# A change to a kernel

A Trainium2 kernel in raw Bass. Each change is traced through the code before it is run; then its result is given, and at the end why.

## The kernel

This version passes the check below. Parts that the changes do not touch are left out, as marked.

~~~python
from contextlib import ExitStack
import concourse.bass as bass
from concourse import mybir
F32 = mybir.dt.float32
F32R = mybir.dt.float32r
BF16 = mybir.dt.bfloat16
I32 = mybir.dt.int32
I16 = mybir.dt.int16
ALU = mybir.AluOpType
ACT = mybir.ActivationFunctionType
AX = mybir.AxisListType
P = 128
LN_EPS = 1e-5
PI = 3.141592653589793
Y0 = (1.0 / (4.0 * PI)) ** 0.5
Y1 = (3.0 / (4.0 * PI)) ** 0.5
REC = 32
C_ONE, C_CUT, C_DIR, C_DST, C_OWN = 20, 21, 22, 25, 26
NF = C_ONE + 1
M_SCALED, M_SA, M_SB, M_VA, M_ALL = 0, 1, 2, 3, 6
N_SUMS = 8
def plan(n_nodes, n_edges):
    nb = -(-n_nodes // P)
    gt = 4
    gsz = gt * P
    groups = (n_edges + nb * (gsz - 1)) // gsz
    groups += 1 - groups % 2
    ep = max(k for k in range(1, P + 1) if n_edges % k == 0)
    return nb, gt, gsz, groups, ep, n_edges // ep
def over_groups(engine, groups, body):
    body(0, 0)
    body(1, 1)
    with engine.Fori(0, (groups - 5) // 2, 1) as i:
        body(2 * i + 2, 0)
        body(2 * i + 3, 1)
    body(groups - 3, 0)
    body(groups - 2, 1)
    body(groups - 1, 0)
def gnn_resnorm(nc, x, src, dst, edge_f, edge_r, edge_w, ws_self, ws_neigh, bs,
                w_in_s, w_in_v, wf1, bf1, w_f2, bf2, w1_s, w1_v, w2_s, w2_v, out):
    N, D = x.shape
    E = src.shape[0]
    LAYERS = ws_self.shape[0]
    C = w_in_s.shape[0]
    K = D // P
    NB, GT, GSZ, G, EP, ET = plan(N, E)
    T = G * GT
    NP = NB * P
    TAIL = N - (NB - 1) * P
    SH = GSZ.bit_length() - 1
    SLICES = [(s, min(s + 512, NP)) for s in range(0, NP, 512)]
    ST = 5
    assert C == P and D == 4 * P and ET % (2 * ST) == 0 and GSZ == 1 << SH and LAYERS == 3
    slots = nc.dram_tensor("edge_slots", (P * T, REC), F32, kind="Internal").ap()
    table = nc.dram_tensor("node_rows", (NP, D), F32, kind="Internal").ap()
    with ExitStack() as ctx:
        def sb(name, shape, dt=F32):
            return ctx.enter_context(nc.sbuf_tensor(name, shape, dt))
        def sem(name):
            return ctx.enter_context(nc.semaphore(name))
        def at(offset, name, shape, dt=F32):
            return nc.alloc_sbuf_tensor_at(name, shape, dt, offset=offset)
        ps = ctx.enter_context(nc.psum_tensor("ps", [P, 8, 512], F32))
        psf = ps[:, :, :].rearrange("p b n -> p (b n)")
        bias = sb("bias", [P, D])
        WIN = sb("WIN", [P, 2, P])
        WF1 = sb("WF1", [P, P], F32R)
        wf1_raw = sb("wf1_raw", [P, P])
        x_in = sb("x_in", [P, 4, D])
        tmp = sb("tmp", [P, 2, 2, D])
# ... lines 71 to 99 left out
        R_AT = -(-nc.sbuf_base // 64) * 64
        R_HT = R_AT + 4 * NB * NP
        R_G = R_HT + 8 * K * NP
        R_WS = R_G + 8 * NB * D
        R_WN = R_WS + 8 * K * D
        R_RAW = R_WN + 8 * K * D
        assert R_RAW + 4 * K * D + 4 * ET <= nc.sbuf_usable_end, (R_RAW + 4 * K * D + 4 * ET, nc.sbuf_usable_end)
        AT = at(R_AT, "AT", [P, NB * NP])
        AT_r = at(R_AT, "AT_r", [P, NB, NP], F32R)
        AT_rounded = AT_r[:, :, :].rearrange("p j n -> p (j n)")
        HT = at(R_HT, "HT", [P, 2, K, NP], F32R)
        GN = at(R_G, "GN", [P, 2, NB, D], F32R)
        Ws = at(R_WS, "Ws", [P, 2, K, D], F32R)
        Wn = at(R_WN, "Wn", [P, 2, K, D], F32R)
        raw = at(R_RAW, "raw", [P, K, D])
# ... lines 115 to 135 left out
        place_lo = ht[:, 13 * ET:14 * ET].bitcast(I32)
        place_hi = ht[:, 14 * ET:15 * ET].bitcast(I32)
        norm = ht[:, 15 * ET:18 * ET]
        SHARE = T // 2
        share = at(R_WS, "share", [P, SHARE * REC])
        oh_dst = at(R_WN, "oh_dst", [P, 4, NP], BF16)
        oh_own = at(R_WN + 8 * NP, "oh_own", [P, 4, P], BF16)
        DH = 5
        deg_hots = at(R_WN, "deg_hots", [EP, DH, NP], BF16)
        degrees = tmp[0:1, :, :, :].rearrange("p a b d -> p (a b d)")[:, 0:NP]
        NC = 1024
        counts_sb = x_in[:, :, :].rearrange("p u n -> p (u n)")
        X = at(R_WN, "X", [P, NB, D])
        XT = at(R_HT + 4 * K * NP, "XT", [P, K, NP])
        TAB = at(R_AT + 4 * K * NP, "TAB", [P, K, NP])
        NA = N_SUMS * P
        agg = at(R_AT, "agg", [P, NB * NA])
        o = R_AT + 4 * NB * NA
        WF = at(o, "WF", [P, 2, 4, P], F32R)
# ... lines 155 to 194 left out
        s = {name: sem(name) for name in (
            "edges_loaded", "x_loaded_0", "x_loaded_1", "x_loaded_2", "x_loaded_3", "weights_loaded",
            "edge_weights_loaded", "raw_loaded", "bias_loaded", "w_hi", "w_split", "pads_written",
            "consts_made", "zeroed", "sort_step", "counts_ready", "blocks_known", "totals_ready", "edge_copied", "norm_sq",
            "norm_ready", "staged", "scattered_0", "scattered_1", "rec_loaded", "rec_split",
            "one_hots", "tile_summed", "block_added", "counts_copied", "counts_added", "deg_hots", "deg_summed", "deg_copied", "deg_ready", "inv_ready",
            "max_ready", "max_turned", "many_ready", "h_turned", "ht_hi", "ht_done", "g_ready", "g_hi",
            "g_done", "dense_ready", "dense_step", "h_ready", "z_ready", "x_turned", "xt_copied", "var_ready", "std_ready", "x1_ready", "table_ready", "table_copied",
            "table_written", "prep", "staged_f", "f_turned", "ft_copied", "hid_ready",
            "hid_abs", "hid_exp", "hid_ln", "hid_done", "w_ready", "msg_ready", "dot_step", "dot_begun", "act_turns", "hid_full", "hid_hi", "vb_hi", "vb_lo", "rec_hi",
            "va_ready", "edges_summed", "agg_added", "agg_zeroed", "filter_prep", "idx_copied",
# ... lines 206 to 208 left out
        block = ctx.enter_context(nc.Block())
        def atleast(eng, semaphore, value):
            if not isinstance(value, int) or value > 0:
                eng.wait_ge(semaphore, value)
        class Chain:
            def __init__(self, eng, semaphore):
                self.eng, self.semaphore, self.n = eng, semaphore, 0
            def __call__(self, instruction):
                instruction.then_inc(self.semaphore, 1)
                self.n += 1
                self.eng.wait_ge(self.semaphore, self.n)
        PREPARED = 11
        SORTED = 24
        HALVES = ET // ST
        @block.sync
        def _(sp):
# ... lines 225 to 228 left out
            sp.dma_start(f_raw, edge_f.rearrange("(p t) c -> p (t c)", p=EP)).then_inc(s["edges_loaded"], 16)
            sp.dma_start(raw[:, :, :], ws_neigh[0, :, :].rearrange("(k p) n -> p k n", p=P)).then_inc(s["raw_loaded"], 16)
            def load_x(b, load):
                n = P if b < NB - 1 else TAIL
                sp.dma_start(x_in[0:n, load % 4, :], x[b * P:b * P + n, :]).then_inc(s[f"x_loaded_{load % 4}"], 16)
            for b in range(4):
                load_x(b, b)
# ... lines 236 to 238 left out
            for i in range(4):
                sp.dma_start(slot_rows[:, i * n:(i + 1) * n], pads[:, :]).then_inc(s["pads_written"], 16)
            sp.wait_ge(s["zeroed"], 3)
            for buf, w in ((WIN[:, 0, :], w_in_s), (WIN[:, 1, :], w_in_v), *((wf1_raw[q:q + NF - 1, :], wf1) for q in range(0, P, 32)),
                           *((wf1_raw[q + NF - 1:q + NF, :], bf1.rearrange("(a f) -> a f", a=1))
                             for q in range(0, P, 32))):
                sp.dma_start(buf, w).then_inc(s["weights_loaded"], 16)
            sp.dma_start(bias[:, :], bs[0:1, :].to_broadcast([P, D])).then_inc(s["bias_loaded"], 16)
            for b in range(4, NB):
                sp.wait_ge(s["h_turned"], b - 3)
                load_x(b, b)
            sp.wait_ge(s["w_split"], 1)
            sp.dma_start(raw[:, :, :], ws_self[0, :, :].rearrange("(k p) n -> p k n", p=P)).then_inc(s["raw_loaded"], 16)
            sp.wait_ge(s["scattered_0"], 16 * ST * (HALVES // 2))
            sp.wait_ge(s["scattered_1"], 16 * ST * (HALVES // 2))
            for i in range(2):
                sp.wait_ge(s["rec_split"], 2 * i)
                sp.dma_start(share[:, :], slot_rows[:, i * SHARE * REC:(i + 1) * SHARE * REC]).then_inc(s["rec_loaded"], 16)
            with sp.Fori(0, LAYERS - 1, 1) as i:
                for u, w in ((0, ws_neigh), (1, ws_self)):
                    sp.wait_ge(s["w_split"], 2 * i + 2 + u)
                    sp.dma_start(raw[:, :, :], w[bass.ds(i + 1, 1), :, :].rearrange("a (k p) n -> p (a k) n", p=P)
                                 ).then_inc(s["raw_loaded"], 16)
                sp.wait_ge(s["dense_step"], 2 * NB * i + 2 * NB)
                sp.dma_start(bias[:, :], bs[bass.ds(i + 1, 1), :].to_broadcast([P, D])).then_inc(s["bias_loaded"], 16)
            for b in range(4):
                load_x(b, NB + b)
            for b in range(4, NB):
                sp.wait_ge(s["z_ready"], b - 3)
                load_x(b, NB + b)
            sp.wait_ge(s["dense_ready"], LAYERS * NB)
            for buf, w in ((rec[:, :], slot_rows), (wf2_raw[:, :], w_f2),
                           (W1[:, 0, :, :], w1_s.rearrange("(f u) c -> f u c", u=2)),
                           (W1[:, 1, :, :], w1_v.rearrange("(f u) c -> f u c", u=2)),
                           (W2[:, 0, :], w2_s), (W2[:, 1, :], w2_v)):
                sp.dma_start(buf, w).then_inc(s["edge_weights_loaded"], 16)
            sp.wait_ge(s["z_ready"], NB)
            sp.dma_start(bf_raw, bf2[0:4 * P].rearrange("(a f) -> a f", a=1).to_broadcast([3, 4 * P])
                         ).then_inc(s["edge_weights_loaded"], 16)
# ... lines 278 to 287 left out
        def _(pool):
# ... lines 289 to 305 left out
            with pool.Fori(0, HALVES // 2, 1) as i:
                for h in range(2):
                    pool.wait_ge(s["staged"], 4 * i + 2 * h + 2)
                    pool.sem_inc(s["turns"], 1)
                    for k in range(ST):
# ... lines 311 to 316 left out
            def add_counts(g, h, counts):
                pool.wait_ge(s["counts_copied"], g + 1)
                atleast(pool, s["counts_added"], g)
                pool.sem_inc(s["turns"], 1)
                b = nc.gpsimd.value_load(group_block[0:1, bass.ds(g, 1)], min_val=0, max_val=NB - 1)
                a = counts[:, bass.ds(b * NP, NC)]
                pool.tensor_tensor(a, a.bitcast(F32), counts_sb[:, h * NC:(h + 1) * NC], ALU.add).then_inc(s["counts_added"], 1)
            too_many = nc.gpsimd.value_load(many[0:1, 0:1], min_val=0, max_val=1)
            with pool.If(too_many):
                over_groups(pool, G, lambda g, h: add_counts(g, h, AT))
            with pool.Else():
                over_groups(pool, G, lambda g, h: add_counts(g, h, AT_rounded))
            pool.wait_ge(s["rec_split"], 5)
            def copy_index(g, h):
                atleast(pool, s["msg_ready"], 16 * (g - 1))
                pool.tensor_copy(gather_idx[:, h, :], dst_idx[:, bass.ds(g * GT, GT)]).then_inc(s["idx_copied"], 1)
                pool.wait_ge(s["idx_copied"], g + 1)
                pool.sem_inc(s["turns"], 1)
            def gather(h, k):
                pool.indirect_dma_start(
                    out=rows[:, h, k, :], out_offset=None, in_=table[:, :],
                    in_offset=bass.IndirectOffsetOnAxis(ap=gather_idx[:, h, k:k + 1], axis=0),
                ).then_inc(gathered[h][k], 16)
# ... lines 340 to 356 left out
            def split_features(g):
                pool.tensor_tensor(rec_f[:, :, 2:4, 0:NF],
                                   rec[:, bass.ds(g * GT * REC, GT * REC)].rearrange("p (k u c) -> p k u c", u=1, c=REC)
                                   [:, :, :, 0:NF].to_broadcast([P, GT, 2, NF]),
                                   rec_hi[:, :, :].rearrange("p k (u c) -> p k u c", u=1).bitcast(F32)
                                   .to_broadcast([P, GT, 2, NF]), ALU.subtract).then_inc(s["staged_f"], 1)
            def split_hidden(g, h):
                pool.wait_ge(s["hid_hi"], g + 1)
                pool.tensor_tensor(hid[:, h, 1, :], h_full, hid[:, h, 0, :].bitcast(F32), ALU.subtract
                                   ).then_inc(s["hid_done"], 1)
# ... lines 367 to 380 left out
        def _(act):
            act.preload_act_table_set("natural_log_exp_and_others")
            er = E_rec.rearrange("p (t c) -> p t c", c=REC)
            act.wait_ge(s["edges_loaded"], 80)
            act.activation(er[:, :, C_DST], dst_i, ACT.Copy).then_inc(s["edge_copied"], 1)
            act.activation(er[:, :, C_CUT], w_raw, ACT.Copy).then_inc(s["edge_copied"], 1)
            act.activation(er[:, :, 0:20], f_raw.rearrange("p (t c) -> p t c", c=20), ACT.Copy).then_inc(s["edge_copied"], 1)
            act.wait_ge(s["norm_sq"], 1)
            act.activation(norm[:, 0:ET], norm[:, ET:2 * ET], ACT.Sqrt).then_inc(s["norm_ready"], 1)
            act.preload_act_table_set("natural_log_exp_and_others")
            def w_hi(w, n):
                act.wait_ge(s["raw_loaded"], 16 * (n + 1))
                act.activation(w[:, 0, :, :], raw[:, :, :], ACT.Copy).then_inc(s["w_hi"], 1)
            def ht_hi(b, done):
                act.wait_ge(s["h_turned"], done + 1)
                act.activation(HT[:, 0, :, b * P:(b + 1) * P], ps[:, b % 2, :].rearrange("p (k n) -> p k n", k=K),
                               ACT.Copy).then_inc(s["ht_hi"], 1)
            def g_hi(b, done):
                act.wait_ge(s["g_ready"], done + 1)
                act.activation(GN[:, 0, b, :], ps[:, 2 + b % 2, :], ACT.Copy).then_inc(s["g_hi"], 1)
            w_hi(Wn, 0)
            act.wait_ge(s["sort_step"], SORTED)
            for b in range(NB):
                ht_hi(b, b)
                g_hi(b, b)
            act.wait_ge(s["deg_summed"], ET)
            act.activation(degrees, psf[0:1, 2048:2048 + NP], ACT.Copy).then_inc(s["deg_copied"], 1)
            def copy_counts(g, h):
                act.wait_ge(s["tile_summed"], GT * (g + 1))
                atleast(act, s["counts_added"], g - 1)
                act.activation(counts_sb[:, h * NC:(h + 1) * NC], psf[:, 1536 * h:1536 * h + NC], ACT.Copy
                               ).then_inc(s["counts_copied"], 1)
            act.wait_ge(s["rec_split"], 5)
            w_hi(Ws, 1)
            over_groups(act, G, copy_counts)
            act.wait_ge(s["tile_summed"], T)
            with act.Fori(0, LAYERS - 1, 1) as i:
                w_hi(Wn, 2 * i + 2)
                for b in range(NB):
                    act.wait_ge(s["dense_step"], 2 * NB * i + 2 * b + 2)
                    act.activation(tmp[:, b % 2, 0, :], tmp[:, b % 2, 1, :], ACT.Relu).then_inc(s["h_ready"], 1)
                    if b >= 1:
                        ht_hi(b - 1, NB * i + NB + b - 1)
                ht_hi(NB - 1, NB * i + 2 * NB - 1)
                w_hi(Ws, 2 * i + 3)
                for b in range(NB):
                    g_hi(b, NB * i + NB + b)
            act.wait_ge(s["var_ready"], 1)
            act.activation(rstd[:, 1, :], rstd[:, 0, :], ACT.Sqrt).then_inc(s["std_ready"], 1)
            act.preload_act_table_set("natural_log_exp_and_others")
            def stage_features(g):
                atleast(act, s["f_turned"], g)
                atleast(act, s["staged_f"], g)
                act.activation(rec_hi[:, :, :],
                               rec[:, bass.ds(g * GT * REC, GT * REC)].rearrange("p (k c) -> p k c", c=REC)[:, :, 0:NF],
                               ACT.Copy).then_inc(s["rec_hi"], 1)
                act.wait_ge(s["rec_hi"], 2 * g + 1)
                act.activation(rec_f[:, :, 0:2, 0:NF], rec_hi[:, :, :].rearrange("p k (u c) -> p k u c", u=1)
                               .bitcast(F32).to_broadcast([P, GT, 2, NF]), ACT.Copy).then_inc(s["rec_hi"], 1)
# ... lines 440 to 453 left out
            def copy_features(g):
                act.wait_ge(s["f_turned"], g + 1)
                atleast(act, s["hid_ready"], g)
                act.activation(f_t, ps[:, 0, :], ACT.Copy).then_inc(s["ft_copied"], 1)
            def hid_1(g):
                act.wait_ge(s["hid_ready"], g + 1)
                act.activation(h_abs, ps[:, 1, :].rearrange("p (u f) -> p u f", f=P), ACT.Abs).then_inc(s["hid_abs"], 1)
                act.wait_ge(s["hid_abs"], g + 1)
                act.activation(h_exp.rearrange("p (u f) -> p u f", f=P), h_abs, ACT.Exp, scale=-1.0).then_inc(s["hid_exp"], 1)
            def hid_2(g):
                act.wait_ge(s["hid_exp"], g + 1)
                act.activation(h_ln, h_exp, ACT.Ln, bias=half[:, :], scale=0.5).then_inc(s["hid_ln"], 1)
            def hid_hi(g, h):
                act.wait_ge(s["hid_full"], g + 1)
                atleast(act, s["w_ready"], GT * (g - 1))
                act.activation(hid[:, h, 0, :], h_full, ACT.Copy).then_inc(s["hid_hi"], 1)
            def gathered_all(g, h):
                return 16 * (g // 2 + 1) if isinstance(g, int) else 8 * g + (16 if h == 0 else 8)
            def begin_dot(g, h, k):
                n = g * GT + k
                act.wait_ge(gathered[h][k], gathered_all(g, h))
                act.sem_inc(s["act_turns"], 1)
                act.activation(dots[:, k, 0, :], rows[:, h, k, P:2 * P], ACT.Copy,
                               scale=rec[:, bass.ds(n * REC + C_DIR, 1)]).then_inc(s["dot_begun"], 1)
            def direct(g, h, k):
                n = g * GT + k
                act.wait_ge(s["msg_ready"], 4 * n + 2)
                act.activation(vb_hi[:, k, :, :], vb[:, k, :, :], ACT.Copy).then_inc(s["vb_hi"], 1)
                for i in range(3):
                    act.activation(msg[:, k, M_VA + i, :], msg[:, k, M_SCALED, :], ACT.Copy,
                                   scale=rec[:, bass.ds(n * REC + C_DIR + i, 1)]).then_inc(s["va_ready"], 1)
# ... lines 485 to 516 left out
            def copy_agg(b):
                act.wait_ge(s["agg_turned"], b + 1)
                if b >= 2:
                    act.wait_ge(s["s_ready"], b - 1)
                for u in range(2):
                    act.activation(agg_t[:, b % 2, 4 * u:4 * u + 4, :],
                                   ps[:, u, :].rearrange("p (m n) -> p m n", m=4), ACT.Copy).then_inc(s["agg_copied"], 1)
# ... lines 524 to 542 left out
        def _(dve):
# ... lines 544 to 603 left out
            assert step.n == SORTED
            def w_lo(w, n):
                dve.wait_ge(s["w_hi"], n + 1)
                v.tensor_tensor(w[:, 1, :, :], raw[:, :, :], w[:, 0, :, :].bitcast(F32), ALU.subtract).then_inc(s["w_split"], 1)
            def ht_lo(b, u, done):
                dve.wait_ge(s["ht_hi"], done + 1)
                v.tensor_tensor(HT[:, 1, :, bass.ds(b * P, P)], ps[:, u, :].rearrange("p (k n) -> p k n", k=K),
                                HT[:, 0, :, bass.ds(b * P, P)].bitcast(F32), ALU.subtract).then_inc(s["ht_done"], 1)
            def g_lo(b, u, done):
                dve.wait_ge(s["g_hi"], done + 1)
                v.tensor_tensor(GN[:, 1, bass.ds(b, 1), :], ps[:, 2 + u:3 + u, :],
                                GN[:, 0, bass.ds(b, 1), :].bitcast(F32), ALU.subtract).then_inc(s["g_done"], 1)
            def stage_edges(i, h):
                atleast(dve, s[f"scattered_{h}"], 16 * ST * i)
                v.tensor_copy(stage[:, h, :, :].rearrange("p k c -> p (k c)"),
                              E_rec[:, bass.ds((i * 2 + h) * (ST * REC), ST * REC)]).then_inc(s["staged"], 1)
                v.tensor_copy(stage_idx[:, h, :], row_i[:, bass.ds((i * 2 + h) * ST, ST)]).then_inc(s["staged"], 1)
            stage_edges(0, 0)
            stage_edges(0, 1)
            w_lo(Wn, 0)
            with v.Fori(0, NB // 2, 1) as i:
                for h in range(2):
                    stage_edges(i + 1, h)
                    ht_lo(2 * i + h, h, 2 * i + h)
                    g_lo(2 * i + h, h, 2 * i + h)
            dve.wait_ge(s["g_ready"], NB)
            dve.wait_ge(s["consts_made"], 9)
            left = HALVES // 2 - NB // 2 - 1
            PER = ET // left // DH * DH
            def degree_hots(t, k):
                atleast(dve, s["deg_summed"], t - DH + 1)
                v.tensor_scalar(deg_hots[:, k % DH, :], iota_n[0:EP, :], E_rec[:, bass.ds(t * REC + C_DST, 1)], None,
                                ALU.is_equal).then_inc(s["deg_hots"], 1)
# ... lines 637 to 645 left out
            for k in range(left * PER, ET):
                degree_hots(k, k)
            dve.wait_ge(s["deg_ready"], 1)
            step(v.tensor_scalar(small[:, 8, :], ps[:, 7, 0:NB], 1.0, None, ALU.max))
            v.reciprocal(inv_deg[:, :], small[:, 8, :]).then_inc(s["inv_ready"], 1)
# ... lines 651 to 660 left out
            step(v.scalar_tensor_tensor(out=pair_block[:, 0:G - 1], in0=group_block[:, 1:G], scalar=16.0,
                                        in1=group_block[:, 0:G - 1], op0=ALU.mult, op1=ALU.add))
            dve.wait_ge(s["scattered_0"], 16 * ST * (HALVES // 2))
            dve.wait_ge(s["scattered_1"], 16 * ST * (HALVES // 2))
            dve.wait_ge(s["many_ready"], 1)
            too_many = v.value_load(many[0:1, 0:1], min_val=0, max_val=1)
            with v.If(too_many):
                v.memset(AT[:, :], 0.0).then_inc(s["prep"], 1)
            with v.Else():
                v.memset(AT_rounded.bitcast(F32), 0.0).then_inc(s["prep"], 1)
            sh = share[:, :].rearrange("p (t c) -> p t c", c=REC)
            for i in range(2):
                dve.wait_ge(s["rec_loaded"], 16 * (i + 1))
                v.tensor_copy(dst_f[:, i * SHARE:(i + 1) * SHARE], sh[:, :, C_DST]).then_inc(s["rec_split"], 1)
                v.tensor_copy(own_f[:, i * SHARE:(i + 1) * SHARE], sh[:, :, C_OWN]).then_inc(s["rec_split"], 1)
            dve.wait_ge(s["rec_split"], 4)
            v.tensor_copy(dst_idx[:, :], dst_f[:, :]).then_inc(s["rec_split"], 1)
            dve.wait_ge(s["prep"], 1)
            w_lo(Ws, 1)
            dve.wait_ge(s["g_ready"], NB)
            def one_hots(g):
                for k in range(GT):
                    t = g * GT + k
                    atleast(dve, s["tile_summed"], t - 3)
                    v.tensor_scalar(oh_dst[:, k % 4, :], iota_n[:, :], dst_f[:, bass.ds(t, 1)], None,
                                    ALU.is_equal).then_inc(s["one_hots"], 1)
                    v.tensor_scalar(oh_own[:, k % 4, :], iota_n[:, 0:P], own_f[:, bass.ds(t, 1)], None,
                                    ALU.is_equal).then_inc(s["one_hots"], 1)
            def add_block(g, h, counts):
                dve.wait_ge(s["tile_summed"], GT * (g + 1))
                atleast(dve, s["block_added"], g)
                b = v.value_load(group_block[0:1, bass.ds(g, 1)], min_val=0, max_val=NB - 1)
                a = counts[:, bass.ds(b * NP + NC, NP - NC)]
                v.tensor_tensor(a, a.bitcast(F32), psf[:, 1536 * h + NC:1536 * h + NP], ALU.add).then_inc(s["block_added"], 1)
            def count_group(g, h, counts):
                one_hots(g)
                if not (isinstance(g, int) and g == 0):
                    add_block(g - 1, 1 - h, counts)
# ... lines 699 to 702 left out
                over_groups(v, G, lambda g, h: count_group(g, h, AT_rounded))
                add_block(G - 1, (G - 1) % 2, AT_rounded)
            dve.wait_ge(s["inv_ready"], 1)
            def combine(l, b):
                dve.wait_ge(s["bias_loaded"], 16 * l + 16)
                dve.wait_ge(s["dense_ready"], l * NB + b + 1)
                pd = 4 + 2 * (b % 2)
                v.scalar_tensor_tensor(out=tmp[:, b % 2, 0, :], in0=ps[:, pd + 1, :], scalar=inv_deg[:, b:b + 1],
                                       in1=bias[:, :], op0=ALU.mult, op1=ALU.add).then_inc(s["dense_step"], 1)
                dve.wait_ge(s["dense_step"], l * (2 * NB) + 2 * b + 1)
                v.tensor_tensor(tmp[:, b % 2, 1, :], tmp[:, b % 2, 0, :], ps[:, pd, :], ALU.add).then_inc(s["dense_step"], 1)
            dve.wait_ge(s["weights_loaded"], 160)
            c = C ** -0.5
            v.tensor_scalar(WIN[:, :, :], WIN[:, :, :], c, None, ALU.mult).then_inc(s["prep"], 1)
            with v.Fori(0, LAYERS - 1, 1) as i:
                w_lo(Wn, 2 * i + 2)
                for b in range(NB):
                    dve.wait_ge(s["h_turned"], NB * i + NB + b - 1 if b >= 2 else NB * i + NB)
                    combine(i, b)
                    if b >= 1:
# ... lines 723 to 725 left out
                for b in range(NB):
                    g_lo(b, b % 2, NB * i + NB + b)
            dve.wait_ge(s["h_turned"], NB * LAYERS)
            for b in range(NB):
                combine(LAYERS - 1, b)
                dve.wait_ge(s["dense_step"], 2 * NB * (LAYERS - 1) + 2 * b + 2)
                load = NB + b
                dve.wait_ge(s[f"x_loaded_{load % 4}"], 16 * (load // 4 + 1))
                v.tensor_tensor(X[:, b, :], x_in[:, load % 4, :], tmp[:, b % 2, 1, :], ALU.add).then_inc(s["z_ready"], 1)
                dve.wait_ge(s["z_ready"], b + 1)
                step(v.bn_stats(stats[:, b, :], X[:, b, :]))
                step(v.bn_aggr(mv[:, b, :], stats[:, b, :]))
            v.tensor_scalar(rstd[:, 0, :], mv[:, :, 1], LN_EPS, None, ALU.add).then_inc(s["var_ready"], 1)
            dve.wait_ge(s["std_ready"], 1)
            step(v.reciprocal(rstd[:, 2, :], rstd[:, 1, :]))
# ... lines 741 to 774 left out
            def finish_hidden(g):
                dve.wait_ge(s["hid_ln"], g + 1)
                atleast(dve, s["hid_hi"], g)
                atleast(dve, s["hid_done"], g)
                v.scalar_tensor_tensor(out=h_full, in0=ps[:, 1, :], scalar=0.0, in1=h_ln,
                                       op0=ALU.max, op1=ALU.add).then_inc(s["hid_full"], 1)
# ... lines 781 to 813 left out
            def add_sums(g, h):
                dve.wait_ge(s["edges_summed"], GT * (g + 1))
                atleast(dve, s["agg_added"], g)
                if isinstance(g, int):
                    b = v.value_load(group_block[0:1, g:g + 1], min_val=0, max_val=NB - 1)
                elif h == 1:
                    two["blocks"] = v.value_load(pair_block[0:1, bass.ds(g, 1)], min_val=0, max_val=17 * (NB - 1))
                    b = (two["blocks"] & 15).with_bounds(min_val=0, max_val=NB - 1)
                else:
                    b = (two["blocks"] >> 4).with_bounds(min_val=0, max_val=NB - 1)
                a = agg[:, bass.ds(b * NA, NA)]
                v.tensor_tensor(a, a, psf[:, (4 + 2 * h) * 512:(6 + 2 * h) * 512], ALU.add).then_inc(s["agg_added"], 1)
            def edge_group(g, h):
                is_first = isinstance(g, int) and g == 0
                is_last = isinstance(g, int) and g == G - 1
                messages(g, h, 0)
                messages(g, h, 1)
                if not is_last:
                    finish_hidden(g + 1)
                messages(g, h, 2)
                if not is_first:
                    add_sums(g - 1, 1 - h)
                messages(g, h, 3)
            over_groups(v, G, edge_group)
            add_sums(G - 1, (G - 1) % 2)
            def softplus(b):
                dve.wait_ge(s["s_step"], 3 * b + 3)
                dve.wait_ge(s["v_copied"], b + 1)
                if b >= 2:
                    dve.wait_ge(s["o_ready"], b - 1)
                v.scalar_tensor_tensor(out=sv[:, b % 2, 0, :], in0=ps[:, 2 + b % 2, 0:P], scalar=0.0,
                                       in1=s_tmp[:, b % 2, 2, :], op0=ALU.max, op1=ALU.add).then_inc(s["sv_ready"], 1)
            def residual(b):
                dve.wait_ge(s["o_ready"], b + 1)
                po = ps[:, 4 + b % 2, :]
                n = b * 4
                v.tensor_tensor(X[:, b, 0:P], X[:, b, 0:P], po[:, 0:P], ALU.add).then_inc(s["z_step"], 1)
                xv = X[:, b, P:].rearrange("p (f i) -> p i f", i=3)
                v.tensor_tensor(xv, xv, po[:, P:].rearrange("p (i f) -> p i f", i=3), ALU.add).then_inc(s["z_step"], 1)
                dve.wait_ge(s["z_step"], n + 2)
                v.bn_stats(stats[:, b, :], X[:, b, :]).then_inc(s["z_step"], 1)
                dve.wait_ge(s["z_step"], n + 3)
                v.bn_aggr(mv[:, b, :], stats[:, b, :]).then_inc(s["z_step"], 1)
# ... lines 857 to 862 left out
            v.tensor_scalar(rstd[:, 0, :], mv[:, :, 1], LN_EPS, None, ALU.add).then_inc(s["var_ready"], 1)
# ... lines 864 to 869 left out
        def _(pe):
# ... lines 871 to 875 left out
            mm(ps[0:EP, 7, 0:NB], lower[0:EP, 0:EP], counts, start=True, stop=True)
            mm(ps[:, 7, 16:16 + NB], ones[0:EP, :], counts, start=True, stop=True).then_inc(s["totals_ready"], 1)
            def turn(source, b, ready):
                for f, a in enumerate(source):
                    last = nc.tensor.transpose(ps[:, b % 2, f * P:(f + 1) * P], a, ident[:, :])
                last.then_inc(s[ready], 1)
            split = ((0, 0), (0, 1), (1, 0))
            def rows_times(bank, b, w):
                for j, (x_part, w_part) in enumerate(split):
                    for f in range(K):
                        last = mm(ps[:, bank, :], HT[:, x_part, f, b * P:(b + 1) * P], w[:, w_part, f, :],
                                  start=(j == 0 and f == 0), stop=(j == 2 and f == K - 1))
                return last
            def times_neighbours(b, done):
                pe.wait_ge(s["ht_done"], done + 1)
                atleast(pe, s["g_done"], done - 1)
                rows_times(2 + b % 2, b, Wn).then_inc(s["g_ready"], 1)
            pe.wait_ge(s["w_split"], 1)
            for b in range(NB + 1):
                if b < NB:
                    pe.wait_ge(s[f"x_loaded_{b % 4}"], 16 * (b // 4 + 1))
                    atleast(pe, s["ht_done"], b - 1)
                    turn([x_in[:, b % 4, f * P:(f + 1) * P] for f in range(K)], b, "h_turned")
                if b >= 1:
                    times_neighbours(b - 1, b - 1)
            def sum_degrees(t, k, first, last):
                pe.wait_ge(s["deg_hots"], t + 1)
                for a, z in SLICES:
                    done = mm(psf[0:1, 2048 + a:2048 + z], ones_bf[0:EP, 0:1], deg_hots[:, k, a:z], start=first, stop=last)
                done.then_inc(s["deg_summed"], 1)
            for k in range(DH):
                sum_degrees(k, k, k == 0, False)
            with pe.Fori(1, ET // DH - 1, 1) as i:
                for k in range(DH):
# ... lines 910 to 913 left out
            for b in range(NB):
                last = mm(ps[:, 7, b:b + 1], degrees[:, b * P:(b + 1) * P], ones[0:1, 0:1], start=True, stop=True)
            last.then_inc(s["deg_ready"], 1)
            pe.wait_ge(s["max_ready"], 1)
            nc.tensor.transpose(ps[0:1, 6, 0:P], small[:, 9, 0:1], ident[:, :]).then_inc(s["max_turned"], 1)
            pe.wait_ge(s["g_done"], NB)
            def count_group(g, h):
                atleast(pe, s["block_added"], g - 1)
                atleast(pe, s["counts_copied"], g - 1)
                for k in range(GT):
                    pe.wait_ge(s["one_hots"], 2 * GT * g + 2 * k + 2)
                    for a, z in SLICES:
                        last = mm(psf[:, 1536 * h + a:1536 * h + z], oh_own[:, k % 4, :], oh_dst[:, k % 4, a:z],
                                  start=(k == 0), stop=(k == GT - 1))
                    last.then_inc(s["tile_summed"], 1)
            over_groups(pe, G, count_group)
            pe.wait_ge(s["many_ready"], 1)
            pe.wait_ge(s["block_added"], G)
            pe.wait_ge(s["counts_added"], G)
            too_many = nc.tensor.value_load(many[0:1, 0:1], min_val=0, max_val=1)
            a_t = AT[:, :].rearrange("p (j n) -> p j n", j=NB)
            def mean_block(bank, b):
                with nc.tensor.If(too_many):
                    for part in range(2):
                        for j in range(NB):
                            mm(ps[:, bank, :], a_t[:, j, b * P:(b + 1) * P], GN[:, part, j, :].bitcast(F32),
                               start=(part == 0 and j == 0), stop=(part == 1 and j == NB - 1))
                with nc.tensor.Else():
                    for part in range(2):
                        for j in range(NB):
                            mm(ps[:, bank, :], AT_r[:, j, b * P:(b + 1) * P], GN[:, part, j, :],
                               start=(part == 0 and j == 0), stop=(part == 1 and j == NB - 1))
            def dense_block(l, b):
                pe.wait_ge(s["dense_step"], l * (2 * NB) + (2 * b - 2 if b >= 2 else 0))
                mean_block(5 + 2 * (b % 2), b)
                rows_times(4 + 2 * (b % 2), b, Ws).then_inc(s["dense_ready"], 1)
            pe.wait_ge(s["w_split"], 2)
            with pe.Fori(0, LAYERS - 1, 1) as i:
                def turn_relu(b):
                    pe.wait_ge(s["h_ready"], NB * i + b + 1)
                    pe.wait_ge(s["ht_done"], NB * i + NB + b - 1)
                    turn([tmp[:, b % 2, 0, f * P:(f + 1) * P] for f in range(K)], b, "h_turned")
                pe.wait_ge(s["g_done"], NB * i + NB)
                pe.wait_ge(s["w_split"], 2 * i + 2)
                for b in range(NB):
                    dense_block(i, b)
                    if b >= 1:
                        turn_relu(b - 1)
                turn_relu(NB - 1)
                pe.wait_ge(s["w_split"], 2 * i + 3)
                for b in range(NB):
                    times_neighbours(b, NB * i + NB + b)
            pe.wait_ge(s["g_done"], NB * LAYERS)
            pe.wait_ge(s["w_split"], 2 * LAYERS)
            for b in range(NB):
                dense_block(LAYERS - 1, b)
# ... lines 970 to 983 left out
            def turn_features(g):
                pe.wait_ge(s["rec_hi"], 2 * g + 2)
                pe.wait_ge(s["staged_f"], g + 1)
                atleast(pe, s["ft_copied"], g)
                for k in range(GT):
                    last = nc.tensor.transpose(ps[:, 0, k * P:(k + 1) * P],
                                               rec_f[:, k, :, :].rearrange("p u c -> p (u c)"), ident[:, :])
                last.then_inc(s["f_turned"], 1)
            def hidden(g):
                pe.wait_ge(s["ft_copied"], g + 1)
                atleast(pe, s["hid_full"], g)
                mm(ps[:, 1, :], WF1[:, :], f_t, start=True, stop=True).then_inc(s["hid_ready"], 1)
            def weights(g, h, k):
                if k == 0:
                    pe.wait_ge(s["hid_done"], g + 1)
                mm(ps[:, 2 + k % 2, :], ones3[:, :], bf3[:, :], start=True, stop=False)
                for j, (h_part, w_part) in enumerate(split):
                    last = mm(ps[:, 2 + k % 2, :], hid[:, h, h_part, k * P:(k + 1) * P], WF[:, w_part, :, :],
                              start=False, stop=(j == 2))
                last.then_inc(s["w_ready"], 1)
# ... lines 1004 to 1047 left out
            def turn_agg(b):
                if b >= 1:
                    pe.wait_ge(s["agg_copied"], 2 * b)
                for m in range(8):
                    last = nc.tensor.transpose(ps[:, m // 4, (m % 4) * P:(m % 4 + 1) * P], ag[:, b, m, :], ident[:, :])
                last.then_inc(s["agg_turned"], 1)
            def mix(b):
                pe.wait_ge(s["agg_copied"], 2 * b + 2)
                if b >= 2:
                    pe.wait_ge(s["sv_ready"], b - 1)
                a = agg_t[:, b % 2, :, :]
                pb = ps[:, 2 + b % 2, :]
                mm(pb[:, 0:P], W1[:, 0, 0, :], a[:, 0, :], start=True, stop=False)
                mm(pb[:, 0:P], W1[:, 0, 1, :], a[:, 1, :], start=False, stop=True)
                mm(pb[:, P:], W1[:, 1, 0, :], a[:, 2:5, :], start=True, stop=False)
                mm(pb[:, P:], W1[:, 1, 1, :], a[:, 5:8, :], start=False, stop=True).then_inc(s["s_ready"], 1)
            def project(b):
                pe.wait_ge(s["sv_ready"], b + 1)
                if b >= 2:
                    pe.wait_ge(s["z_step"], 4 * (b - 1))
                for m in range(4):
                    last = mm(ps[:, 4 + b % 2, m * P:(m + 1) * P], sv[:, b % 2, m, :], W2[:, min(m, 1), :],
                              start=True, stop=True)
                last.then_inc(s["o_ready"], 1)
# ... lines 1072 to 1079 left out
INS = ("x", "src", "dst", "edge_attr_20", "edge_attr_3", "edge_weight",
# ... lines 1081 to 1083 left out
def kernel(**inputs):
# ... lines 1085 to 1089 left out
    for name in INS:
        a = np.ascontiguousarray(inputs[name])
        arrays[f"in_{name}"] = a
        args.append(nc.dram_tensor(f"in_{name}", a.shape, mybir.dt.from_np(a.dtype), kind="ExternalInput").ap())
    shape = inputs["x"].shape
    out = nc.dram_tensor("out", shape, F32, kind="ExternalOutput").ap()
# ... lines 1096 to 1099 left out
~~~

## The check

Each version is built for the chip and then run in the instruction-level simulator with its race detector on. The run must end, and the outputs must be finite and agree with the reference within bounds. A version can fail by a data race, a semaphore race, a deadlock, NaN or inf, wrong values, a read of memory that it has not written, or a refusal by the build. The simulator fills memory that was never written with NaN and refuses most reads of bytes that still belong to an earlier tile.

## Change 1, to the kernel above

~~~diff
--- before.py
+++ after.py
@@ -108,6 +108,7 @@
         AT_r = at(R_AT, "AT_r", [P, NB, NP], F32R)
         AT_rounded = AT_r[:, :, :].rearrange("p j n -> p (j n)")
         HT = at(R_HT, "HT", [P, 2, K, NP], F32R)
+        S0 = at(R_HT + 4 * K * NP, "S0", [P, K, NP])
         GN = at(R_G, "GN", [P, 2, NB, D], F32R)
         Ws = at(R_WS, "Ws", [P, 2, K, D], F32R)
         Wn = at(R_WN, "Wn", [P, 2, K, D], F32R)
@@ -136,8 +137,9 @@
         place_lo = ht[:, 13 * ET:14 * ET].bitcast(I32)
         place_hi = ht[:, 14 * ET:15 * ET].bitcast(I32)
         norm = ht[:, 15 * ET:18 * ET]
-        SHARE = T // 2
-        share = at(R_WS, "share", [P, SHARE * REC])
+        SHARE = T // 4
+        shares = (x_in[:, :, :].rearrange("p u n -> p (u n)")[:, 0:SHARE * REC],
+                  tmp[:, :, :, :].rearrange("p a b n -> p (a b n)")[:, 0:SHARE * REC])
         oh_dst = at(R_WN, "oh_dst", [P, 4, NP], BF16)
         oh_own = at(R_WN + 8 * NP, "oh_own", [P, 4, P], BF16)
         DH = 5
@@ -199,7 +201,7 @@
             "norm_ready", "staged", "scattered_0", "scattered_1", "rec_loaded", "rec_split",
             "one_hots", "tile_summed", "block_added", "counts_copied", "counts_added", "deg_hots", "deg_summed", "deg_copied", "deg_ready", "inv_ready",
             "max_ready", "max_turned", "many_ready", "h_turned", "ht_hi", "ht_done", "g_ready", "g_hi",
-            "g_done", "dense_ready", "dense_step", "h_ready", "z_ready", "x_turned", "xt_copied", "var_ready", "std_ready", "x1_ready", "table_ready", "table_copied",
+            "g_done", "own_ready", "own_copied", "dense_ready", "dense_step", "h_ready", "z_ready", "x_turned", "xt_copied", "var_ready", "std_ready", "x1_ready", "table_ready", "table_copied",
             "table_written", "prep", "staged_f", "f_turned", "ft_copied", "hid_ready",
             "hid_abs", "hid_exp", "hid_ln", "hid_done", "w_ready", "msg_ready", "dot_step", "dot_begun", "act_turns", "hid_full", "hid_hi", "vb_hi", "vb_lo", "rec_hi",
             "va_ready", "edges_summed", "agg_added", "agg_zeroed", "filter_prep", "idx_copied",
@@ -244,16 +246,19 @@
                              for q in range(0, P, 32))):
                 sp.dma_start(buf, w).then_inc(s["weights_loaded"], 16)
             sp.dma_start(bias[:, :], bs[0:1, :].to_broadcast([P, D])).then_inc(s["bias_loaded"], 16)
+            sp.wait_ge(s["w_split"], 1)
+            sp.dma_start(raw[:, :, :], ws_self[0, :, :].rearrange("(k p) n -> p k n", p=P)).then_inc(s["raw_loaded"], 16)
             for b in range(4, NB):
                 sp.wait_ge(s["h_turned"], b - 3)
                 load_x(b, b)
-            sp.wait_ge(s["w_split"], 1)
-            sp.dma_start(raw[:, :, :], ws_self[0, :, :].rearrange("(k p) n -> p k n", p=P)).then_inc(s["raw_loaded"], 16)
             sp.wait_ge(s["scattered_0"], 16 * ST * (HALVES // 2))
             sp.wait_ge(s["scattered_1"], 16 * ST * (HALVES // 2))
-            for i in range(2):
-                sp.wait_ge(s["rec_split"], 2 * i)
-                sp.dma_start(share[:, :], slot_rows[:, i * SHARE * REC:(i + 1) * SHARE * REC]).then_inc(s["rec_loaded"], 16)
+            sp.wait_ge(s["h_turned"], NB)
+            sp.wait_ge(s["deg_ready"], 1)
+            for i in range(4):
+                if i >= 2:
+                    sp.wait_ge(s["rec_split"], 2 * (i - 1))
+                sp.dma_start(shares[i % 2], slot_rows[:, i * SHARE * REC:(i + 1) * SHARE * REC]).then_inc(s["rec_loaded"], 16)
             with sp.Fori(0, LAYERS - 1, 1) as i:
                 for u, w in ((0, ws_neigh), (1, ws_self)):
                     sp.wait_ge(s["w_split"], 2 * i + 2 + u)
@@ -326,7 +331,7 @@
                 over_groups(pool, G, lambda g, h: add_counts(g, h, AT))
             with pool.Else():
                 over_groups(pool, G, lambda g, h: add_counts(g, h, AT_rounded))
-            pool.wait_ge(s["rec_split"], 5)
+            pool.wait_ge(s["rec_split"], 9)
             def copy_index(g, h):
                 atleast(pool, s["msg_ready"], 16 * (g - 1))
                 pool.tensor_copy(gather_idx[:, h, :], dst_idx[:, bass.ds(g * GT, GT)]).then_inc(s["idx_copied"], 1)
@@ -400,9 +405,20 @@
                 act.activation(GN[:, 0, b, :], ps[:, 2 + b % 2, :], ACT.Copy).then_inc(s["g_hi"], 1)
             w_hi(Wn, 0)
             act.wait_ge(s["sort_step"], SORTED)
+            def copy_own(b):
+                act.wait_ge(s["own_ready"], b + 1)
+                act.activation(S0[:, :, b * P:(b + 1) * P], ps[:, 4 + b % 2, :].rearrange("p (k n) -> p k n", k=K),
+                               ACT.Copy).then_inc(s["own_copied"], 1)
             for b in range(NB):
                 ht_hi(b, b)
                 g_hi(b, b)
+                if b == 1:
+                    act.wait_ge(s["pads_written"], 64)
+                    w_hi(Ws, 1)
+                if b >= 2:
+                    copy_own(b - 2)
+            copy_own(NB - 2)
+            copy_own(NB - 1)
             act.wait_ge(s["deg_summed"], ET)
             act.activation(degrees, psf[0:1, 2048:2048 + NP], ACT.Copy).then_inc(s["deg_copied"], 1)
             def copy_counts(g, h):
@@ -410,8 +426,7 @@
                 atleast(act, s["counts_added"], g - 1)
                 act.activation(counts_sb[:, h * NC:(h + 1) * NC], psf[:, 1536 * h:1536 * h + NC], ACT.Copy
                                ).then_inc(s["counts_copied"], 1)
-            act.wait_ge(s["rec_split"], 5)
-            w_hi(Ws, 1)
+            act.wait_ge(s["rec_split"], 9)
             over_groups(act, G, copy_counts)
             act.wait_ge(s["tile_summed"], T)
             with act.Fori(0, LAYERS - 1, 1) as i:
@@ -621,11 +636,15 @@
             stage_edges(0, 0)
             stage_edges(0, 1)
             w_lo(Wn, 0)
-            with v.Fori(0, NB // 2, 1) as i:
+            def split_blocks(i):
                 for h in range(2):
                     stage_edges(i + 1, h)
                     ht_lo(2 * i + h, h, 2 * i + h)
                     g_lo(2 * i + h, h, 2 * i + h)
+            split_blocks(0)
+            w_lo(Ws, 1)
+            with v.Fori(1, NB // 2, 1) as i:
+                split_blocks(i)
             dve.wait_ge(s["g_ready"], NB)
             dve.wait_ge(s["consts_made"], 9)
             left = HALVES // 2 - NB // 2 - 1
@@ -668,15 +687,14 @@
                 v.memset(AT[:, :], 0.0).then_inc(s["prep"], 1)
             with v.Else():
                 v.memset(AT_rounded.bitcast(F32), 0.0).then_inc(s["prep"], 1)
-            sh = share[:, :].rearrange("p (t c) -> p t c", c=REC)
-            for i in range(2):
+            for i in range(4):
+                sh = shares[i % 2].rearrange("p (t c) -> p t c", c=REC)
                 dve.wait_ge(s["rec_loaded"], 16 * (i + 1))
                 v.tensor_copy(dst_f[:, i * SHARE:(i + 1) * SHARE], sh[:, :, C_DST]).then_inc(s["rec_split"], 1)
                 v.tensor_copy(own_f[:, i * SHARE:(i + 1) * SHARE], sh[:, :, C_OWN]).then_inc(s["rec_split"], 1)
-            dve.wait_ge(s["rec_split"], 4)
+            dve.wait_ge(s["rec_split"], 8)
             v.tensor_copy(dst_idx[:, :], dst_f[:, :]).then_inc(s["rec_split"], 1)
             dve.wait_ge(s["prep"], 1)
-            w_lo(Ws, 1)
             dve.wait_ge(s["g_ready"], NB)
             def one_hots(g):
                 for k in range(GT):
@@ -703,6 +721,7 @@
                 over_groups(v, G, lambda g, h: count_group(g, h, AT_rounded))
                 add_block(G - 1, (G - 1) % 2, AT_rounded)
             dve.wait_ge(s["inv_ready"], 1)
+            dve.wait_ge(s["own_copied"], NB)
             def combine(l, b):
                 dve.wait_ge(s["bias_loaded"], 16 * l + 16)
                 dve.wait_ge(s["dense_ready"], l * NB + b + 1)
@@ -710,11 +729,14 @@
                 v.scalar_tensor_tensor(out=tmp[:, b % 2, 0, :], in0=ps[:, pd + 1, :], scalar=inv_deg[:, b:b + 1],
                                        in1=bias[:, :], op0=ALU.mult, op1=ALU.add).then_inc(s["dense_step"], 1)
                 dve.wait_ge(s["dense_step"], l * (2 * NB) + 2 * b + 1)
-                v.tensor_tensor(tmp[:, b % 2, 1, :], tmp[:, b % 2, 0, :], ps[:, pd, :], ALU.add).then_inc(s["dense_step"], 1)
+                blocks = lambda a: a.rearrange("p (k n) -> p k n", k=K)
+                own = S0[:, :, b * P:(b + 1) * P] if isinstance(l, int) and l == 0 else blocks(ps[:, pd, :])
+                v.tensor_tensor(blocks(tmp[:, b % 2, 1, :]), blocks(tmp[:, b % 2, 0, :]), own, ALU.add
+                                ).then_inc(s["dense_step"], 1)
             dve.wait_ge(s["weights_loaded"], 160)
             c = C ** -0.5
             v.tensor_scalar(WIN[:, :, :], WIN[:, :, :], c, None, ALU.mult).then_inc(s["prep"], 1)
-            with v.Fori(0, LAYERS - 1, 1) as i:
+            for i in range(LAYERS - 1):
                 w_lo(Wn, 2 * i + 2)
                 for b in range(NB):
                     dve.wait_ge(s["h_turned"], NB * i + NB + b - 1 if b >= 2 else NB * i + NB)
@@ -890,6 +912,10 @@
                 pe.wait_ge(s["ht_done"], done + 1)
                 atleast(pe, s["g_done"], done - 1)
                 rows_times(2 + b % 2, b, Wn).then_inc(s["g_ready"], 1)
+            def times_own(b):
+                pe.wait_ge(s["w_split"], 2)
+                atleast(pe, s["own_copied"], b - 1)
+                rows_times(4 + b % 2, b, Ws).then_inc(s["own_ready"], 1)
             pe.wait_ge(s["w_split"], 1)
             for b in range(NB + 1):
                 if b < NB:
@@ -898,11 +924,16 @@
                     turn([x_in[:, b % 4, f * P:(f + 1) * P] for f in range(K)], b, "h_turned")
                 if b >= 1:
                     times_neighbours(b - 1, b - 1)
+                if b >= 3:
+                    times_own(b - 3)
+            times_own(NB - 2)
+            times_own(NB - 1)
             def sum_degrees(t, k, first, last):
                 pe.wait_ge(s["deg_hots"], t + 1)
                 for a, z in SLICES:
                     done = mm(psf[0:1, 2048 + a:2048 + z], ones_bf[0:EP, 0:1], deg_hots[:, k, a:z], start=first, stop=last)
                 done.then_inc(s["deg_summed"], 1)
+            pe.wait_ge(s["own_copied"], NB)
             for k in range(DH):
                 sum_degrees(k, k, k == 0, False)
             with pe.Fori(1, ET // DH - 1, 1) as i:
@@ -944,11 +975,15 @@
                             mm(ps[:, bank, :], AT_r[:, j, b * P:(b + 1) * P], GN[:, part, j, :],
                                start=(part == 0 and j == 0), stop=(part == 1 and j == NB - 1))
             def dense_block(l, b):
-                pe.wait_ge(s["dense_step"], l * (2 * NB) + (2 * b - 2 if b >= 2 else 0))
-                mean_block(5 + 2 * (b % 2), b)
-                rows_times(4 + 2 * (b % 2), b, Ws).then_inc(s["dense_ready"], 1)
+                atleast(pe, s["dense_step"], l * (2 * NB) + (2 * b - 2 if b >= 2 else 0))
+                if l == 0:
+                    mean_block(5 + 2 * (b % 2), b)
+                    pe.sem_inc(s["dense_ready"], 1)
+                else:
+                    mean_block(5 + 2 * (b % 2), b)
+                    rows_times(4 + 2 * (b % 2), b, Ws).then_inc(s["dense_ready"], 1)
             pe.wait_ge(s["w_split"], 2)
-            with pe.Fori(0, LAYERS - 1, 1) as i:
+            for i in range(LAYERS - 1):
                 def turn_relu(b):
                     pe.wait_ge(s["h_ready"], NB * i + b + 1)
                     pe.wait_ge(s["ht_done"], NB * i + NB + b - 1)
~~~

### Trace

1. The diff, in order.
 - Adds `S0` at `R_HT + 4 * K * NP`, F32 [P, K, NP].
 - `SHARE` becomes T // 4. `share` (at R_WS) becomes two views, `shares`, over `x_in` and `tmp`.
 - New semaphores `own_ready` and `own_copied`.
 - sync: the ws_self load moves ahead of the x loads. New waits on `h_turned` NB and `deg_ready`. Four share loads with a wait only from i = 2.
 - gpsimd and scalar: `rec_split` target 5 becomes 9.
 - scalar: `copy_own`, with `w_hi(Ws, 1)` moved to b == 1.
 - vector: `w_lo(Ws, 1)` moved, first block pair peeled. Four share reads. `combine` takes S0 at l = 0. The layer loop is unrolled.
 - tensor: `times_own` into banks 4 and 5. A wait on `own_copied` before degrees. `dense_block` at l = 0 signals with `pe.sem_inc`. The loop is unrolled.

2. S0 bytes. HT is [P, 2, K, NP] of 4 bytes, so `HT[:, 1]` starts at R_HT + 4·K·NP: S0 is exactly the low half. Does `copy_own(b)` destroy a low part still needed? It waits `own_ready` b+1, incremented on the last matmul of `times_own(b)`. Its reader `times_neighbours(b)` was issued earlier on the PE, and matmuls complete in program order. No reader of the old block b remains. In layer 0, `ht_lo` on block b follows dense_step, h_ready, h_turned and ht_hi, all after `combine(0, b)` read S0. The XT alias already uses these bytes as F32. S0 is written before it is read, since vector waits `own_copied` NB.

3. Deadlock around the early Ws. sync waits `w_split` 1, loads ws_self, then x blocks 4 onward. Scalar at b = 1 runs `w_hi(Ws, 1)` after `g_hi(1)`. Vector runs `split_blocks(0)`, then `w_lo(Ws, 1)`, giving w_split 2.
 The PE at b = 1 and 2 runs `times_neighbours` 0 and 1, needing only ht_done 1 and 2. At b = 3 it turns block 3 (ht_done 2) and runs `times_neighbours(2)` (ht_done 3, after vector's second pair starts). Then `times_own(0)` needs w_split 2, already reached.
 Scalar at b = 2 needs g_ready 3 before `copy_own(0)`, and g_ready 3 precedes `times_own(0)` on the PE. No cycle.
 Trips: b = 3..NB cover own blocks 0..NB-3, and two trailing calls finish NB-2 and NB-1. Scalar copies the same NB blocks.

4. Banks 4 and 5. `times_own(b)` waits `own_copied` b-1, so block b-2 in the same bank has been copied. Degrees write psf from 2048, which is bank 4 onward, and the added `pe.wait_ge(s["own_copied"], NB)` precedes them. These bank handoffs are ordered.

5. Share buffers. Is x_in free when the first share lands? `h_turned` NB says every transpose of x_in is done. Is tmp free? `deg_ready` 1 follows the matmuls that read `degrees`. Scalar's later `counts_sb` write into x_in waits `rec_split` 9, which is 4·2 + 1, after the four share copies. Pool's 9 agrees too. Slice sizes depend on G: T // 4 = G, so G·32 floats must fit 2048, that is G ≤ 64. N and E are not printed, so the slice cannot be evaluated.

6. Share semaphore. sync now runs:
 `if i >= 2: sp.wait_ge(s["rec_split"], 2 * (i - 1))`
 `sp.dma_start(shares[i % 2], ...).then_inc(s["rec_loaded"], 16)`
 For i = 0 and i = 1 nothing stands between the two loads, so both are in flight on `rec_loaded`. Vector waits `rec_loaded` 16 at i = 0 and then reads `shares[0]`.
 Which increments can make 16? Each DMA contributes 16 in parts, from engines that finish independently. For example, 10 from load 0 and 6 from load 1 reach 16 while load 0 is incomplete. The Trainium skill's page on DMA: Bandwidth & Descriptors describes exactly this: two DMAs in flight sharing one semaphore let the wait for the first pass on the second's completions, and issue on one queue does not order completion.
 In the earlier version the second load waited `rec_split` 2, set by vector after its wait on 16, so only one load was ever in flight. That wait now exists only for i = 2 and 3.
 At i = 1 the target is 32, the sum of both, so that wait is sound unless load 2 adds to it. Load 2 waits rec_split 2, which vector reaches before its second wait. Load 1 may still be in flight, so load 2's increments can also help meet 32; likewise load 3 for 48. Three of the four waits are therefore ambiguous; the last, 64, is not.

7. Is the i = 0 wait protected elsewhere? Vector's preceding waits are `scattered_0`, `scattered_1` and `many_ready`; none reports load 0's completion. The suspicion stands.

8. Layer 0 completion signal. `dense_block` ends with `mean_block(...)` then `pe.sem_inc(s["dense_ready"], 1)`. Before, the increment rode on the last matmul of `rows_times`. Does the standalone increment prove that the mean matmuls are done? The PSUM — Partial Sum Buffer page of the Trainium skill says semaphore operations run on the sequencer, which waits for dispatch and not completion, so such an increment can fire with the matmul in flight. `combine(0, b)` waits `dense_ready` b+1 and then reads `ps[:, pd + 1, :]`, the bank being written. No drain is printed. Whether leaving `nc.tensor.If` drains the engine cannot be told from the printed lines. This is a second likely fault, an unordered PSUM write and read.

9. Remaining places. `combine` uses 3-D rearranged views of equal shape [P, K, 128] for tmp and S0; at l = 1 one operand is PSUM, which vector allows. The Python loop makes i an int, so `l == 0` resolves at build; sync and scalar keep Fori with the same counts. At l = 1, b = 0 the target is 2·NB. `w_lo(Wn, 2)` still waits w_hi 3. The `pads_written` 64 wait guards the early Ws write against pads, whose address is in left-out lines. Edge-phase code is partly left out and is not needed.

10. Weighing. Both the `rec_loaded` wait and the `dense_ready` increment lack a real completion order. The first is met earlier, before any count group, and is the plain form of a wait that different increments can meet. The second follows at layer 0 and would be a data race. The forecast is a semaphore race on `rec_loaded`, with a PSUM data race as the main alternative.

Verdict before the run: it fails with a semaphore race (chance of passing: 10 in 100).

### Result

The version failed with a semaphore race.

~~~text
SemaphoreRace: DVE (I-2495) waits for semaphore $124 rec_loaded >= 16, which can be met by SP (I-141) (incremented it to 16) and also by SP (I-142) (incremented it to 32): on hardware the wait may pass after either.
~~~

## Trying a fix

Step 6 found it: I-141 and I-142 are share loads 0 and 1, both able to meet DVE's `rec_loaded >= 16`. Each buffer needs its own semaphore, keeping both loads in flight. Step 8's standalone `dense_ready` increment likewise proves no completion; it must ride on the last mean matmul.

~~~diff
--- before.py
+++ after.py
@@ -199,5 +199,5 @@
             "edge_weights_loaded", "raw_loaded", "bias_loaded", "w_hi", "w_split", "pads_written",
             "consts_made", "zeroed", "sort_step", "counts_ready", "blocks_known", "totals_ready", "edge_copied", "norm_sq",
-            "norm_ready", "staged", "scattered_0", "scattered_1", "rec_loaded", "rec_split",
+            "norm_ready", "staged", "scattered_0", "scattered_1", "rec_loaded", "rec_loaded_1", "rec_split",
             "one_hots", "tile_summed", "block_added", "counts_copied", "counts_added", "deg_hots", "deg_summed", "deg_copied", "deg_ready", "inv_ready",
             "max_ready", "max_turned", "many_ready", "h_turned", "ht_hi", "ht_done", "g_ready", "g_hi",
@@ -259,5 +259,6 @@
                 if i >= 2:
                     sp.wait_ge(s["rec_split"], 2 * (i - 1))
-                sp.dma_start(shares[i % 2], slot_rows[:, i * SHARE * REC:(i + 1) * SHARE * REC]).then_inc(s["rec_loaded"], 16)
+                sp.dma_start(shares[i % 2], slot_rows[:, i * SHARE * REC:(i + 1) * SHARE * REC]
+                             ).then_inc(s[("rec_loaded", "rec_loaded_1")[i % 2]], 16)
             with sp.Fori(0, LAYERS - 1, 1) as i:
                 for u, w in ((0, ws_neigh), (1, ws_self)):
@@ -690,5 +691,5 @@
             for i in range(4):
                 sh = shares[i % 2].rearrange("p (t c) -> p t c", c=REC)
-                dve.wait_ge(s["rec_loaded"], 16 * (i + 1))
+                dve.wait_ge(s[("rec_loaded", "rec_loaded_1")[i % 2]], 16 * (i // 2 + 1))
                 v.tensor_copy(dst_f[:, i * SHARE:(i + 1) * SHARE], sh[:, :, C_DST]).then_inc(s["rec_split"], 1)
                 v.tensor_copy(own_f[:, i * SHARE:(i + 1) * SHARE], sh[:, :, C_OWN]).then_inc(s["rec_split"], 1)
@@ -964,20 +965,23 @@
             too_many = nc.tensor.value_load(many[0:1, 0:1], min_val=0, max_val=1)
             a_t = AT[:, :].rearrange("p (j n) -> p j n", j=NB)
-            def mean_block(bank, b):
+            def mean_block(bank, b, signal=False):
                 with nc.tensor.If(too_many):
                     for part in range(2):
                         for j in range(NB):
-                            mm(ps[:, bank, :], a_t[:, j, b * P:(b + 1) * P], GN[:, part, j, :].bitcast(F32),
-                               start=(part == 0 and j == 0), stop=(part == 1 and j == NB - 1))
+                            last = mm(ps[:, bank, :], a_t[:, j, b * P:(b + 1) * P], GN[:, part, j, :].bitcast(F32),
+                                      start=(part == 0 and j == 0), stop=(part == 1 and j == NB - 1))
+                    if signal:
+                        last.then_inc(s["dense_ready"], 1)
                 with nc.tensor.Else():
                     for part in range(2):
                         for j in range(NB):
-                            mm(ps[:, bank, :], AT_r[:, j, b * P:(b + 1) * P], GN[:, part, j, :],
-                               start=(part == 0 and j == 0), stop=(part == 1 and j == NB - 1))
+                            last = mm(ps[:, bank, :], AT_r[:, j, b * P:(b + 1) * P], GN[:, part, j, :],
+                                      start=(part == 0 and j == 0), stop=(part == 1 and j == NB - 1))
+                    if signal:
+                        last.then_inc(s["dense_ready"], 1)
             def dense_block(l, b):
                 atleast(pe, s["dense_step"], l * (2 * NB) + (2 * b - 2 if b >= 2 else 0))
                 if l == 0:
-                    mean_block(5 + 2 * (b % 2), b)
-                    pe.sem_inc(s["dense_ready"], 1)
+                    mean_block(5 + 2 * (b % 2), b, True)
                 else:
                     mean_block(5 + 2 * (b % 2), b)
~~~

Loads 0 and 2 raise `rec_loaded`, loads 1 and 3 raise `rec_loaded_1`; each buffer's waits are 16, then 32. The `rec_split` waits of 2 and 4 keep one load in flight per semaphore. Either branch adds one completed `dense_ready` increment per block in layer 0. The remaining risks are one more semaphore and a hidden conflict in left-out uses of `tmp`, `x_in` or banks 4 and 5. A pass is likely. Chance of passing: 77 in 100.

The patched version passed the check.

The run confirms the patched version as a whole; it was not run on a chip. Separate semaphores cure the `rec_loaded` race and keep loads 0 and 1 in flight together, giving up no overlap. Moving layer 0's `dense_ready` increment onto the last mean matmul was not tested alone, so the run does not prove that the checker would have reported the standalone one.

## Why change 1 failed

The rule comes from the Trainium skill (DMA: Bandwidth & Descriptors): when two DMAs in flight share a semaphore, a wait for less than the full count of both can pass on partial increments from each. With both in flight, only a wait for everything issued so far is sound. Before the change, load 1's wait for `rec_split` 2 kept one load in flight. A chip could be harmed too: the skill reports stale partitions observed on trn2 from this pattern, and stale `dst_f` and `own_f` would give wrong counts.

The trace in hindsight. Step 6 decided it, and its count holds: the waits for 16, 32 and 48 are ambiguous, the wait for 64 is not. Step 8's hazard is removed in the patched version, but the message is silent on it, and no run had the standalone increment without the first race. Whether leaving `nc.tensor.If` drains the engine stays open. The patched version leaves the placement of `S0`, the early `Ws` split and the bank reuse of steps 2 to 4 as they were, and the check accepts those. Step 5's limit G ≤ 64 follows from the printed buffer sizes. Whether G keeps to it depends on N and E, which are not printed; the patched version passes with the same slices.

To carry over. When a single load buffer becomes two and the wait between the first two DMAs is dropped, check what each wait counts. Either each buffer has its own semaphore and its next load waits for the consumer, or the wait asks for the full count of every load that can be in flight on the shared semaphore.
